# A change to a kernel

A Trainium2 kernel in Tile. Each change is traced through the code before it is run; then its result is given, and at the end why.

## The inputs

The reference program's inputs, by name, type and shape:

~~~text
x: float32 [4, 512, 256]
ctx_2048: float32 [4, 1024, 512]
mask_S_fk1: float32 [512]
mask_S_fk0: float32 [512]
L0_xattn_Wq: float32 [256, 1024]
L0_xattn_Wk: float32 [512, 1024]
L0_xattn_Wv: float32 [512, 1024]
L0_xattn_Wo: float32 [1024, 256]
L0_xattn_bo: float32 [256]
L0_xattn_token_indices_A: int32 [2]
L0_xattn_token_indices_B: int32 [2]
L1_xattn_wq: float32 [256, 256]
L1_xattn_wk: float32 [512, 64]
L1_xattn_wv: float32 [512, 64]
L1_xattn_wo: float32 [256, 256]
L1_xattn_norm_w: float32 [256]
L2_xattn_Wq: float32 [256, 1024]
L2_xattn_Wk: float32 [512, 1024]
L2_xattn_Wv: float32 [512, 1024]
L2_xattn_Wo: float32 [1024, 256]
L2_xattn_bo: float32 [256]
L2_xattn_token_indices_A: int32 [2]
L2_xattn_token_indices_B: int32 [2]
L3_xattn_Wq: float32 [256, 1024]
L3_xattn_Wk: float32 [512, 1024]
L3_xattn_Wv: float32 [512, 1024]
L3_xattn_Wo: float32 [1024, 256]
L3_xattn_bo: float32 [256]
L3_xattn_token_indices_A: int32 [2]
L3_xattn_token_indices_B: int32 [2]
~~~

## The kernel

This version passes the check below. Parts that the changes do not touch are left out, as marked.

~~~python
from contextlib import ExitStack
import concourse.bass as bass
import concourse.tile as tile
from concourse import mybir
from concourse.masks import make_identity
from concourse._compat import with_exitstack
FP = mybir.dt.float32
BF = mybir.dt.bfloat16
I32 = mybir.dt.int32
AF = mybir.ActivationFunctionType
ALU = mybir.AluOpType
AX = mybir.AxisListType
PSUM = bass.MemoryType.PSUM
P = 128
B, S, C = 4, 512, 256
T, CT = 1024, 512
NI = S // P
NT = T // P
KC = C // P
KT = CT // P
EPS = 1e-5
SUPPRESS = 20.0
class Group:
    def __init__(self, **kw):
        self.__dict__.update(kw)
        self.masked = self.l != 1
        self.rows = [slice(64 * j, 64 * (j + 1)) for j in range(2)]
        self.name = f"{self.l}_{self.b}_{self.u}"
def units(b):
    out = []
    for l in range(4):
        for u in range(8):
            out.append(
                Group(l=l, b=b, u=u, p=u, r=u // 2, h=u % 2, first=u == 0, last=u == 7)
# ... lines 35 to 46 stand in the diff
    steps = []
    for turns in zip(MASKED_TURNS, GROUPED_TURNS):
        steps.append([None if s == "." else streams[int(s)].pop(0) for s in turns])
        assert all(g is None or g.masked == (n == 0) for n, g in enumerate(steps[-1]))
    assert not any(streams)
    return steps
@with_exitstack
def kernel_body(ctx: ExitStack, tc: tile.TileContext, a: dict, out: bass.AP):
    nc = tc.nc
    def pool(name, **kw):
        return ctx.enter_context(tc.tile_pool(name=name, bufs=1, **kw))
    sb = pool("sb")
    ps = pool("ps", space=PSUM)
    def t_(shape, tag, name, bufs=1, dtype=FP):
        return sb.tile(shape, dtype, tag=tag, name=name, bufs=bufs)
    ps_all = ps.tile([P, 8, S], FP, tag="ps", name="ps")
# ... lines 63 to 69 stand in the diff
                    (n for n in range(0, 8, 2) if n in free and n + 1 in free),
                    key=lambda n: max(free[n], free[n + 1]),
# ... lines 72 to 77 stand in the diff
            self.ap = ps_all[:, at : at + width, :].rearrange("p n q -> p (n q)")
        def back(self):
# ... lines 80 to 88 stand in the diff
    ones = t_([P, P], "ones", "ones")
    nc.vector.memset(ones, 1.0)
    eps = t_([P, 1], "eps", "eps")
    nc.vector.memset(eps, EPS)
    sel = t_([P, 4, 32], "sel", "sel")
    nc.vector.tensor_copy(
        sel, ident.rearrange("p (g d) -> p g d", d=32)[:, :, 16:17].to_broadcast([P, 4, 32])
# ... lines 96 to 104 left out
    part = t_([P, 5], "part", "part")
# ... lines 106 to 117 left out
    NX = 4 * len(MASKED)
    FAR = 4.0 * T
    rank = t_([P, NX], "rank", "rank")
    key_rows = {}
    def order_keys():
        tok_i = t_([1, NX], "tok_i", "tok_i", dtype=I32)
        tok_f = t_([P, NX], "tok_f", "tok_f")
        for i, l in enumerate(MASKED):
            for j, n in enumerate("AB"):
                at = 4 * i + 2 * j
                (nc.sync, nc.scalar)[j].dma_start(
                    out=tok_i[:, at : at + 2],
                    in_=a[f"L{l}_xattn_token_indices_{n}"].rearrange("(o n) -> o n", o=1),
                )
        nc.vector.memset(tok_f, 0.0)
        nc.vector.tensor_copy(tok_f[0:1, :], tok_i)
        tok_place = Place(1)
# ... lines 135 to 141 stand in the diff
            return t.rearrange("p (j o) -> p j o", o=1).to_broadcast([P, NX, NX])
        def of_i(t):
            return t.rearrange("p (o i) -> p o i", o=1).to_broadcast([P, NX, NX])
        tok, valid, first, far = (t_([P, NX], n, n) for n in ("tok", "valid", "first", "far"))
        pos, key = t_([P, NT], "pos", "pos"), t_([P, NT], "key", "key")
        col, some = t_([P, 1], "col", "col"), t_([P, 4], "some", "some")
        before = square(0)
# ... lines 149 to 168 left out
        nc.vector.reduce_sum(rank, same, axis=AX.X)
# ... lines 170 to 180 left out
        nc.vector.reduce_sum(key, beyond, axis=AX.X)
# ... lines 182 to 187 left out
        nc.vector.scalar_tensor_tensor(
            key[:, 0:1], key[:, 0:1], some[:, 2:3], some[:, 1:2], ALU.mult, ALU.add
        )
        for b in range(B):
            key_rows[b] = t_([P, NT], f"key_rows{b}", f"key_rows{b}", dtype=I32)
            nc.vector.tensor_scalar(key_rows[b], key, float(T * b), None, ALU.add)
# ... lines 194 to 202 stand in the diff
            for n, name in enumerate(("mask_S_fk1", "mask_S_fk0")):
                nc.sync.dma_start(
                    out=m[64 * j + 3 * n : 64 * j + 3 * n + 3, :], in_=a[name].partition_broadcast(3)
                )
        nc.vector.tensor_scalar(m, m, 1.0, SUPPRESS, ALU.subtract, ALU.mult)
        total = st_tile("mask_total", (P, S))
        nc.vector.memset(total, 0.0)
        for n in range(3):
            low = st_tile(f"mask_bf{n}", (P, S)).bitcast(BF)[:, 0:S]
            nc.vector.tensor_copy(low, m)
            wide = st_tile(f"mask_wide{n}", (P, S))
            nc.vector.tensor_copy(wide, low)
            nc.vector.scalar_tensor_tensor(
                total, wide, part[:, n : n + 1], total, ALU.mult, ALU.add
            )
            if n < 2:
# ... lines 219 to 235 stand in the diff
            aug_k[l] = t_([P, P], f"aug_k{l}", f"aug_k{l}", dtype=BF)
            nc.vector.scalar_tensor_tensor(
                aug_k[l], at[1], part[:, 4:5], at[0], ALU.mult, ALU.add
# ... lines 239 to 244 left out
    xs, ctx_t = {}, {}
    x_all = t_([P, 4, KC, S], "x", "x")
    x_free, x_at = [0, 1, 2, 3], {}
    def new_state(l, b):
        x_at[l, b] = x_free.pop(0)
        xs[l, b] = x_all[:, x_at[l, b]]
# ... lines 251 to 256 stand in the diff
            if not first:
                return t_(list(shape), "stage", name)
            at_slot[0] += 1
            return st_slot(at_slot[0]).rearrange("p (i c) -> p i c", i=shape[1])
        def part_x():
            raw = raw_tile(f"xraw{b}", (P, NI, C))
            nc.sync.dma_start(out=raw, in_=a["x"][b].rearrange("(i p) c -> p i c", p=P))
            def rest():
# ... lines 265 to 267 left out
                for kc in range(KC):
                    for i in range(NI):
                        nc.tensor.transpose(
                            m[:, kc * S + i * P : kc * S + (i + 1) * P],
                            raw[:, i, kc * P : (kc + 1) * P], ident,
                        )
                return lambda: (nc.scalar.copy(x, m.rearrange("p (k q) -> p k q", q=S)), w.back())
# ... lines 275 to 281 stand in the diff
                    out=raw[:, i, :], out_offset=None,
                    in_=a["ctx_2048"].rearrange("b t c -> (b t) c"),
                    in_offset=bass.IndirectOffsetOnAxis(
# ... lines 285 to 287 left out
            def rest():
                w = Place()
                m = w.ap
                for k in range(KT):
                    for i in range(2):
                        nc.tensor.transpose(
                            m[:, (2 * k + i) * P : (2 * k + i + 1) * P],
# ... lines 295 to 332 stand in the diff
            nc.sync.dma_start(
                out=g.wq,
                in_=a[f"L{g.l}_xattn_Wq"][:, g.p * P : (g.p + 1) * P].rearrange("(k p) c -> p k c", p=P),
            )
        elif g.h == 0:
            g.wq = w_tile(g, "q1", KC, 1)
            nc.gpsimd.memset(g.wq, 0.0)
            for k in range(KC):
                nc.sync.dma_start(
                    out=g.wq[:, k, :].rearrange("p (g d) -> p g d", d=32)[:, :, 0:16],
                    in_=a["L1_xattn_wq"][k * P : (k + 1) * P, :].rearrange(
                        "p (g r d) -> p g r d", r=4, d=16
                    )[:, :, g.r, :],
# ... lines 346 to 352 stand in the diff
            nc.gpsimd.memset(g.wo, 0.0)
            for i in range(4):
# ... lines 355 to 379 stand in the diff
            g.kt = g.kts[0]
        if part == 0:
# ... lines 382 to 414 stand in the diff
        w = g.v_place
        m = w.ap
        def evacuate():
            nc.scalar.copy(g.v[:, 4 * n : 4 * n + 4, :], m.rearrange("p (t q) -> p t q", q=P))
            w.back()
            if not g.masked:
                v = g.v.rearrange("p t (g d) -> p t g d", d=32)
                nc.scalar.copy(
                    v[:, 4 * n : 4 * n + 4, :, 16:17],
                    ones[:, 0:16].rearrange("p (t g o) -> p t g o", t=4, o=1),
                )
        return evacuate
    def project_q(g):
# ... lines 428 to 449 left out
    def reciprocal_rows(out_, in_, room):
        turned = room[:, 0:S]
        short = t_([P, S // 32, 1], "short", f"short{len(turns)}")
        turns.append(0)
        nc.vector.transpose(turned, in_)
        nc.vector.reciprocal(short, turned.rearrange("p (c r) -> p c r", r=32)[:, :, 0:1])
        nc.vector.transpose(
            out_.rearrange("p (c r) -> p c r", r=32), short.to_broadcast([P, S // 32, 32])
        )
    turns = []
# ... lines 460 to 462 left out
    def rms_norm(b, room):
        x, xn, nw = xs[1, b], gq[b, "xn"], columns["L1_xattn_norm_w"]
        w = Place(1)
        m = w.ap
        for k in range(KC):
            nc.tensor.matmul(m, lhsT=ones, rhs=xn[:, k, :], start=(k == 0), stop=(k == KC - 1))
        def evacuate():
            inv = t_([P, S], "stage", f"inv{b}")
            nc.scalar.activation(inv, m, AF.Sqrt, bias=eps, scale=1.0 / C)
            w.back()
            reciprocal_rows(inv, inv, room)
            for k in range(KC):
                nc.vector.scalar_tensor_tensor(
                    xn[:, k, :], x[:, k, :], nw[:, k : k + 1], inv, ALU.mult, ALU.mult
                )
        return evacuate
    def maxima_pair(g, i):
        for odd, w in enumerate(logits_pair(g, i)):
# ... lines 481 to 485 left out
    def logits_pair(g, i):
        ws = [Place(), Place()]
        for odd in range(2):
            for j in range(2):
                rows = slice(64 * odd + 32 * j, 64 * odd + 32 * (j + 1))
# ... lines 491 to 495 left out
    def lower_queries(g):
        w = Place(1)
        m = w.ap
        for n in range(NI):
            for c in range(4):
                column = NI * (c % 2) + n
                nc.tensor.matmul(
                    m[32 * c : 32 * (c + 1), n * P : (n + 1) * P],
                    lhsT=g.mcol[:, column : column + 1].to_broadcast([P, 32]), rhs=ident,
                    start=True, stop=True,
                )
        nc.vector.scalar_tensor_tensor(g.qt, m, row16[:, 1:2], g.qt, ALU.mult, ALU.add)
        w.back()
    def exponentials_pair(g, i):
        for odd, w in enumerate(logits_pair(g, i)):
# ... lines 511 to 518 stand in the diff
            m = w.ap
            keys = slice(t * P, (t + 1) * P)
            for j in range(2):
                nc.tensor.matmul(
                    m[:, j * S : (j + 1) * S], lhsT=g.kt[g.rows[j], keys], rhs=g.qt[g.rows[j], :],
                    start=True, stop=t > 0,
                )
            if t == 0:
                for j in range(2):
                    nc.tensor.matmul(
                        m[:, j * S : (j + 1) * S], lhsT=aug_k[g.l][g.rows[j], keys],
                        rhs=aug_q[g.rows[j], :], start=False, stop=True,
                    )
            nc.scalar.copy(g.st[t], m)
            if t:
                w.back()
                top = g.mx_place.ap
# ... lines 536 to 543 stand in the diff
            for j in range(2):
                rows = g.rows[j]
                if not g.masked:
                    rows = slice(64 * g.h + 32 * j, 64 * g.h + 32 * (j + 1))
                at, first, last = rows, 0, NT - 1
                if not g.masked:
                    at = slice(64 * (t % 2) + 32 * j, 64 * (t % 2) + 32 * (j + 1))
                    first, last = t % 2, NT - 2 + t % 2
                nc.tensor.matmul(
                    g.po[at, :], lhsT=g.v[:, t, rows], rhs=g.st[t][:, j * S : (j + 1) * S],
                    start=(t == first), stop=(t == last),
                )
    def keep_even(g):
        if g.h == 0:
            gq[g.b, "o"] = t_([P, S], "o1", f"o1_{g.name}")
        nc.scalar.copy(gq[g.b, "o"][64 * g.h : 64 * (g.h + 1), :], g.po[0:64, :])
    def keep_odd(g):
        half = gq[g.b, "o"][64 * g.h : 64 * (g.h + 1), :]
        nc.vector.tensor_tensor(half, half, g.po[64:128, :], ALU.add)
        g.place.back()
    def sums_grouped(g):
        g.place = Place(1)
        g.psum = g.place.ap
        nc.tensor.matmul(
            g.psum, lhsT=sel.rearrange("p g d -> p (g d)"), rhs=gq[g.b, "o"], start=True, stop=True
        )
    def over_quarter(out_, of, op):
# ... lines 571 to 607 stand in the diff
        if t == 0:
# ... lines 609 to 622 stand in the diff
        def add(n):
            for j in range(2):
                nc.tensor.matmul(
                    g.psum[g.rows[j], :], lhsT=ones[:, 0:64], rhs=parts_of[n][:, j * S : (j + 1) * S],
                    start=(n == 0), stop=(n == NT - g.now),
                )
        for t in range(NT):
# ... lines 630 to 634 left out
            if t >= g.now:
                add(t - g.now)
        add(NT - g.now)
        g.ot = t_([P, S], "ot", f"ot_{g.name}", bufs=3)
    def running_sum(g, t):
        nc.gpsimd.tensor_tensor(g.acc, g.st[0] if t == 1 else g.acc, g.st[t], ALU.add)
    def normalise_grouped(g, room):
        g.ot = t_([P, S], "ot", f"ot_{g.name}", bufs=3)
        reciprocal_rows(g.ot, g.psum, room)
# ... lines 644 to 661 stand in the diff
        g.ot = t_([P, S], "ot", f"ot_{g.name}", bufs=3)
        nc.vector.transpose(
            g.ot.rearrange("p (c r) -> p c r", r=32), short.to_broadcast([P, S // 32, 32])
        )
    def normalise(g):
        reciprocal_sums(g)
        scale_out(g)
    def scale_out(g):
        nc.vector.tensor_tensor(g.ot, g.po, g.ot, ALU.mult)
        g.place.back()
    def project_out(g):
        x, acc = xs[g.l, g.b], xs.get((g.l + 1, g.b))
        opens = acc is None
        if opens:
            acc = new_state(g.l + 1, g.b)
# ... lines 677 to 686 left out
        def add():
            if g is masked[-1]:
                for i in range(0, NI, 2):
                    add_last(slice(i * P, (i + 2) * P))
                    store(g.b, range(i, i + 2))
                left[g.b] = -1
            elif opens and g.masked:
                bo = columns[f"L{g.l}_xattn_bo"]
                for k in range(KC):
                    nc.vector.scalar_tensor_tensor(
                        acc[:, k, :], y[:, k, :], bo[:, k : k + 1], x[:, k, :], ALU.add, ALU.add
                    )
            else:
                nc.vector.tensor_tensor(acc, y, x if opens else acc, ALU.add)
            if opens and not g.masked:
                drop_state(g.l, g.b)
            w.back()
        left[g.b] -= 1
        return add
    def store(b, blocks=range(NI)):
# ... lines 707 to 715 left out
        count = len(blocks)
# ... lines 717 to 719 left out
        if blocks[-1] == NI - 1:
            drop_state(4, b)
        w.back()
        nc.sync.dma_start(
            out=out[b].rearrange("(i p) c -> p i c", p=P)[:, blocks[0] : blocks[-1] + 1, :],
            in_=o[:, 0:count, :],
        )
    steps = order()
# ... lines 728 to 734 stand in the diff
        return masked[n] if n < len(masked) else None
    def head(g):
        return steps[step_of[1, g.b, 0]][1]
    def share(g):
        g.kt = head(g).kts[g.h]
        if g.h == 1:
            g.qt = steps[step_of[1, g.b, g.u - 1]][1].qts[1]
    parts = {}
    for b in range(B):
        first = next(g for g in masked if (g.b, g.l, g.u) == (b, 0, 0))
        for n, part_of in enumerate(load_parts(b, first.n == 0)):
            at_step = -1
# ... lines 747 to 754 stand in the diff
            done = w()
            if callable(done):
                done()
# ... lines 758 to 784 stand in the diff
    for n in range(len(steps) + 2):
        g, lam = at(n)
        follows, coming = at(n + 1)
        soon = at(n + 2)[1]
# ... lines 789 to 815 stand in the diff
        pairs = []
        def pass_events(us):
            while events and events[0][0] < us:
                events.pop(0)[1]()
        def behind_exponentials():
            pass_events(99.0)
            while late:
                late.pop(0)()
        def pair(i):
            if i == 0:
                behind_exponentials()
# ... lines 827 to 915 stand in the diff
            fill.append((1.7, lambda: project_q(follows)))
        if soon and soon.first:
# ... lines 918 to 937 stand in the diff
                pair(pairs.pop(0)[1])
                now += 1.0
                pairs = [(max(at, now + 1.6), i) for at, i in pairs]
            done = w()
            now += us
            if callable(done):
                pass_events(now)
                done()
        while pairs:
            pair(pairs.pop(0)[1])
        behind_exponentials()
        if coming and not follows:
# ... lines 950 to 962 stand in the diff
                store(b)
def kernel(**inputs):
    import numpy as _np
# ... lines 966 to 982 left out
~~~

## The check

Each version is built for the chip and then run in the instruction-level simulator with its race detector on. The run must end, and the outputs must be finite and agree with the reference within bounds. A version can fail by a data race, a semaphore race, a deadlock, NaN or inf, wrong values, a read of memory that it has not written, or a refusal by the build. The simulator fills memory that was never written with NaN and refuses most reads of bytes that still belong to an earlier tile. Tile gives a tile its slot at its first write; tiles of one tag take their slots in the order in which the code first writes them, while other ready work may be reordered; a deadlock over slots is found when the kernel is built.

## Change 1, to the kernel above

~~~diff
--- before.py
+++ after.py
@@ -35,12 +35,12 @@
             )
     return out
 MASKED_TURNS = (
-    "00000000111....1111100000000..0011111111000000000000"
-    "00111111111111111100000000..001111111100000011111111"
+    "00000000111....1111100000000..00000000111100000000111"
+    "1..111111110000111111110000..000000111111110011111111"
 )
 GROUPED_TURNS = (
-    "...........00000000....11111111....................."
-    ".....00000000........11111111......................."
+    "...........00000000.........11.111111................"
+    "00000000..................11111111..................."
 )
 def order():
     streams = [units(0) + units(2), units(1) + units(3)]
@@ -63,7 +63,7 @@
     given_back = dict.fromkeys(range(8), 0)
     returns = [0]
     class Place:
-        def __init__(self, width=2):
+        def __init__(self, width=2, beside=None):
             free = given_back
             if width == 2:
                 at = min(
@@ -72,6 +72,8 @@
                 )
             else:
                 at = min(free, key=lambda n: free[n] + (2 if n ^ 1 in free else 0))
+                if beside and beside.banks[0] ^ 1 in free:
+                    at = beside.banks[0] ^ 1
             self.banks = range(at, at + width)
             for n in self.banks:
                 del free[n]
@@ -80,9 +82,12 @@
             returns[0] += 1
             for n in self.banks:
                 given_back[n] = returns[0]
-    st_all = t_([P, 2, NT + 1, 2 * S], "st", "st")
+    st_all = t_([P, 15, 2 * S], "st", "st")
+    ACC, TOP = 12, 14
     def st_slot(n):
-        return st_all[:, n // (NT + 1), n % (NT + 1), :]
+        return st_all[:, n, :]
+    def ring(n):
+        return st_slot(n % 12)
     ctx.enter_context(tc.manual_schedule())
     ident = t_([P, P], "ident", "ident")
     make_identity(nc, ident)
@@ -135,7 +140,7 @@
         tok_all = tok_place.ap[:, 0:NX]
         nc.tensor.matmul(tok_all, lhsT=ones, rhs=tok_f, start=True, stop=True)
         def room(n, k=NX):
-            return st_slot(17)[:, n * 256 : n * 256 + k]
+            return st_slot(ACC)[:, n * 256 : n * 256 + k]
         def square(n):
             return room(n, NX * NX).rearrange("p (j i) -> p j i", i=NX)
         def of_j(t):
@@ -194,9 +199,9 @@
         nc.vector.scalar_tensor_tensor(rank, rank, 1.0, valid, ALU.add, ALU.mult)
         nc.vector.tensor_scalar(rank, rank, 1.0, None, ALU.subtract)
     def load_masks():
-        def st_tile(name, shape, _n=[8]):
+        def st_tile(name, shape, _n=[9]):
             _n[0] += 1
-            return st_slot(_n[0])[:, 0 : shape[1]]
+            return st_slot(_n[0] // 2)[:, _n[0] % 2 * S :][:, 0 : shape[1]]
         m = st_tile("mask", (P, S))
         nc.vector.memset(m, 0.0)
         for j in range(2):
@@ -219,17 +224,14 @@
                 nc.vector.tensor_tensor(m, m, wide, ALU.subtract)
         nc.vector.tensor_copy(aug_q, total)
     def make_keys():
-        key = st_slot(15)[:, 0:P]
+        key = st_slot(ACC + 1)[:, 0:P]
         nc.gpsimd.iota(
             key, pattern=[[1, P]], base=0, channel_multiplier=0, allow_small_or_imprecise_dtypes=True
         )
         for i, l in enumerate(MASKED):
             at = []
             for j in range(2):
-                t = st_slot(15 + i // 2)[:, (1 + 2 * (i % 2) + j) * P : (2 + 2 * (i % 2) + j) * P]
-                one, two = (rank[:, 4 * i + 2 * j + n : 4 * i + 2 * j + n + 1] for n in range(2))
-                nc.vector.tensor_scalar(t, key, one, None, ALU.is_equal)
-                nc.vector.scalar_tensor_tensor(t, key, two, t, ALU.is_equal, ALU.max)
+                t = st_slot(ACC + 1)[:, (1 + 2 * i + j) * P : (2 + 2 * i + j) * P]
                 at.append(t)
             nc.vector.scalar_tensor_tensor(at[0], at[1], 0.5, at[0], ALU.is_lt, ALU.mult)
             nc.vector.tensor_scalar(at[0], at[0], part[:, 3:4], None, ALU.mult)
@@ -251,6 +253,18 @@
         return xs[l, b]
     def drop_state(l, b):
         x_free.append(x_at[l, b])
+    A11, A12, S3, A22, S1, S2, S4 = range(7)
+    def of_context(b, i):
+        return ctx_t[b][:, 2 * i : 2 * i + 2, :]
+    def on_pool(out_, one, other, op):
+        nc.gpsimd.tensor_tensor(out_, one, other, op)
+    def combine_context(b):
+        x = lambda i: of_context(b, i)
+        on_pool(x(S1), x(S3), x(A22), ALU.add)
+        on_pool(x(S2), x(S1), x(A11), ALU.subtract)
+        on_pool(x(S4), x(A12), x(S2), ALU.subtract)
+    def combine_context_last(b):
+        on_pool(of_context(b, S3), of_context(b, S3), of_context(b, A11), ALU.subtract)
     def load_parts(b, first):
         at_slot = [-1]
         def raw_tile(name, shape):
@@ -275,7 +289,7 @@
             return rest
         def part_ctx(n):
             if n == 0:
-                ctx_t[b] = t_([P, KT, T], "ctx", f"ctx{b}", bufs=3)
+                ctx_t[b] = t_([P, 14, S], "ctx", f"ctx{b}", bufs=2)
             raw = raw_tile(f"craw_{b}_{n}", (P, 2, CT))
             for i in range(2):
                 nc.gpsimd.indirect_dma_start(
@@ -295,38 +309,53 @@
                             raw[:, i, k * P : (k + 1) * P], ident,
                         )
                 def evacuate():
+                    half, at = n // 2, 2 * P * (n % 2)
                     nc.scalar.copy(
-                        ctx_t[b][:, :, 2 * n * P : 2 * (n + 1) * P],
+                        ctx_t[b][:, 4 * half : 4 * half + 4, at : at + 2 * P],
                         m.rearrange("p (k q) -> p k q", q=2 * P),
                     )
                     w.back()
+                    if n == 3:
+                        combine_context(b)
+                        if not first:
+                            combine_context_last(b)
                 return evacuate
             return rest
         context = [lambda n=n: part_ctx(n) for n in range(4)]
         return [part_x] + context if first else context + [part_x]
     def w_tile(g, n, kk, bufs):
         return t_([P, kk, P], f"w{n}", f"w{n}_{g.name}", bufs=bufs)
-    def load_k(g):
-        if g.masked or g.first:
-            g.wk = load_kv(g, "k")
-    def load_kv(g, n):
-        w = w_tile(g, n, KT, 2)
-        if g.masked:
+    def load_grouped_kv(g, n):
+        w = w_tile(g, "1", KT, 1)
+        nc.gpsimd.memset(w, 0.0)
+        for k in range(KT):
             nc.sync.dma_start(
-                out=w,
-                in_=a[f"L{g.l}_xattn_W{n}"][:, g.p * P : (g.p + 1) * P].rearrange("(k p) c -> p k c", p=P),
+                out=w[:, k, :].rearrange("p (g d) -> p g d", d=32)[:, :, 0:16],
+                in_=a[f"L1_xattn_w{n}"][k * P : (k + 1) * P, :].rearrange("p (g d) -> p g d", d=16),
             )
-        else:
-            nc.gpsimd.memset(w, 0.0)
-            for k in range(KT):
-                nc.sync.dma_start(
-                    out=w[:, k, :].rearrange("p (g d) -> p g d", d=32)[:, :, 0:16],
-                    in_=a[f"L1_xattn_w{n}"][k * P : (k + 1) * P, :].rearrange("p (g d) -> p g d", d=16),
-                )
         return w
-    def load_v(g):
-        if g.masked or g.first:
-            g.wv = load_kv(g, "v")
+    def load_pair(kind, q, w=None):
+        g = masked[2 * q]
+        if w is None:
+            w = t_([P, KT, 2 * P], "w2", f"w{kind}_{g.name}")
+        nc.sync.dma_start(
+            out=w,
+            in_=a[f"L{g.l}_xattn_W{kind}"][:, g.p * P : (g.p + 2) * P].rearrange("(k p) c -> p k c", p=P),
+        )
+        weights[kind, q] = w
+    weights = {}
+    def combine_weights(kind, q):
+        w = weights[kind, q]
+        t = t_([P, 3, 2, P], "t2", f"t{kind}_{masked[2 * q].name}")
+        b11, b12, b21, b22 = (
+            w[:, 2 * i : 2 * i + 2, j * P : (j + 1) * P] for i in range(2) for j in range(2)
+        )
+        t3, t2, t4 = (t[:, i] for i in range(3))
+        on_pool(t3, b12, b22, ALU.subtract)
+        on_pool(b12, b12, b11, ALU.subtract)
+        on_pool(t2, b22, b12, ALU.subtract)
+        on_pool(t4, b21, t2, ALU.subtract)
+        weights[kind, q] = [b11, b12, b21, b22, t2, t3, t4]
     def load_q(g):
         if g.masked:
             g.wq = w_tile(g, "q", KC, 2)
@@ -346,7 +375,7 @@
                 )
     def load_o(g):
         if g.masked or g.h == 1:
-            g.wo = t_([P, C], "wo", f"wo_{g.name}", bufs=4)
+            g.wo = t_([P, C], "wo", f"wo_{g.name}", bufs=3)
         if g.masked:
             nc.sync.dma_start(out=g.wo, in_=a[f"L{g.l}_xattn_Wo"][g.p * P : (g.p + 1) * P, :])
         elif g.h == 1:
@@ -355,25 +384,83 @@
                 at = 64 * i + 16 * g.r
                 nc.sync.dma_start(out=g.wo[32 * i : 32 * i + 16, :], in_=a["L1_xattn_wo"][at : at + 16, :])
     gq = {}
-    def k_half(g, n):
-        k_part(g, n, 0)
-        return k_part(g, n, 1)
-    def k_part(g, n, part):
-        if not g.masked:
-            return k_grouped(g, n, part)
-        if n == 0 and part == 0:
+    def k_plain(g, n, w, b, j):
+        if n == 0:
             g.kt = t_([P, T], "kt", f"kt_{g.name}", bufs=2)
-        if part == 0:
-            g.k_place = Place(1)
-        w = g.k_place
-        m = w.ap
-        for k in (2 * part, 2 * part + 1):
+        place = Place(1)
+        m = place.ap
+        for k in range(KT):
             nc.tensor.matmul(
-                m, lhsT=g.wk[:, k, :], rhs=ctx_t[g.b][:, k, n * 512 : (n + 1) * 512],
+                m, lhsT=w[:, k, j * P : (j + 1) * P], rhs=ctx_t[b][:, 4 * n + k, :],
                 start=(k == 0), stop=(k == KT - 1),
             )
-        if part:
-            return lambda: (nc.scalar.copy(g.kt[:, n * 512 : (n + 1) * 512], m), w.back())
+        return lambda: (nc.scalar.copy(g.kt[:, n * 512 : (n + 1) * 512], m), place.back())
+    def pair_products(kind, q):
+        pair_of = masked[2 * q : 2 * q + 2]
+        b = pair_of[0].b
+        b11, t1, b21, b22, t2, t3, t4 = weights[kind, q]
+        at = {}
+        u2, u3 = (t_([P, S], n, f"{n}_{kind}_{pair_of[0].name}") for n in ("u2", "u3"))
+        def to(j, half):
+            g = pair_of[j]
+            return (g.kt if kind == "k" else g.vt)[:, half * S : (half + 1) * S]
+        def product(name, i, w, onto=None):
+            if onto is None:
+                at[name] = Place(1)
+            else:
+                at[name] = at.pop(onto)
+            m = at[name].ap
+            x = of_context(b, i)
+            if kind == "k":
+                for k in range(2):
+                    nc.tensor.matmul(
+                        m, lhsT=w[:, k, :], rhs=x[:, k, :], start=onto is None and k == 0, stop=k == 1
+                    )
+            else:
+                for t in range(4):
+                    cols = slice(t * P, (t + 1) * P)
+                    for k in range(2):
+                        nc.tensor.matmul(
+                            m[:, cols], lhsT=x[:, k, cols], rhs=w[:, k, :],
+                            start=onto is None and k == 0, stop=k == 1,
+                        )
+        def keep(name, out_, plus=None, sum_=None, back=False):
+            nc.scalar.copy(out_, at[name].ap)
+            if back:
+                at.pop(name).back()
+            if plus is not None:
+                on_pool(out_ if sum_ is None else sum_, out_, plus, ALU.add)
+        def p1():
+            for j, g in enumerate(pair_of):
+                if kind == "k":
+                    g.kt = t_([P, T], "kt", f"kt_{g.name}", bufs=2)
+                else:
+                    g.v = t_([P, NT, P], "v", f"v_{g.name}", bufs=2)
+                    g.vt = g.v.rearrange("p t q -> p (t q)")
+            product("1", A11, b11)
+            return lambda: keep("1", u2)
+        def p6():
+            product("6", S2, t2)
+            return lambda: keep("6", to(1, 0), plus=u2, sum_=u2, back=True)
+        def p7():
+            product("7", S3, t3)
+            return lambda: keep("7", u3, plus=u2)
+        def p2():
+            product("11", A12, b21, onto="1")
+            return lambda: keep("11", to(0, 0), back=True)
+        def p4():
+            product("21", A22, t4, onto="7")
+            return lambda: keep("21", to(0, 1), plus=u2, back=True)
+        def p5():
+            product("5", S1, t1)
+            return lambda: keep("5", to(1, 1), plus=u3)
+        def p3():
+            product("12", S4, b22, onto="5")
+            return lambda: keep("12", to(1, 0), plus=u2, back=True)
+        return [(1.75, p) for p in (p1, p6, p7, p2, p4, p5, p3)]
+    def grouped_terms(half, part):
+        blocks = ((A11,), (A12,)) if half == 0 else ((A11, S3), (A22,))
+        return [(2 * x + k, 2 * part + k) for x in blocks[part] for k in range(2)]
     def k_grouped(g, h, part):
         if h == 0 and part == 0:
             g.kts = [t_([P, T // 2], f"kt1{i}", f"kt1{i}_{g.name}") for i in range(2)]
@@ -382,33 +469,34 @@
             g.k_place = Place(1)
         w = g.k_place
         m = w.ap
-        for k in (2 * part, 2 * part + 1):
+        for half in range(2):
+            terms = grouped_terms(half, part)
             for odd in range(2):
-                nc.tensor.matmul(
-                    m[64 * odd : 64 * (odd + 1), :], lhsT=g.wk[:, k, 64 * h : 64 * (h + 1)],
-                    rhs=ctx_t[g.b][:, k, :].rearrange("p (i e q) -> p e i q", e=2, q=P)[:, odd],
-                    start=(k == 0), stop=(k == KT - 1),
-                )
+                for i, (x, k) in enumerate(terms):
+                    nc.tensor.matmul(
+                        m[64 * odd : 64 * (odd + 1), 2 * P * half : 2 * P * (half + 1)],
+                        lhsT=g.wk[:, k, 64 * h : 64 * (h + 1)],
+                        rhs=ctx_t[g.b][:, x, :].rearrange("p (i e q) -> p e i q", e=2, q=P)[:, odd],
+                        start=(part == 0 and i == 0), stop=(part == 1 and i == len(terms) - 1),
+                    )
         if part:
             return lambda: (
                 nc.scalar.activation(g.kts[h], m, AF.Identity, bias=row16[:, 0:1]), w.back()
             )
-    def v_half(g, n):
-        v_begin(g, n)
-        return v_end(g, n)
     def v_begin(g, n):
         if n == 0:
-            g.v = t_([P, NT, P], "v" if g.masked else "v1", f"v_{g.name}", bufs=2 if g.masked else 1)
+            g.v = t_([P, NT, P], "v1", f"v_{g.name}")
         g.v_place = Place(1)
         v_quarter(g, n, 0)
     def v_quarter(g, n, half):
         m = g.v_place.ap
+        terms = grouped_terms(n, 0) + grouped_terms(n, 1)
         for t in range(2 * half, 2 * half + 2):
-            for k in range(KT):
+            for i, (x, k) in enumerate(terms):
                 nc.tensor.matmul(
                     m[:, t * P : (t + 1) * P],
-                    lhsT=ctx_t[g.b][:, k, (4 * n + t) * P : (4 * n + t + 1) * P], rhs=g.wv[:, k, :],
-                    start=(k == 0), stop=(k == KT - 1),
+                    lhsT=ctx_t[g.b][:, x, t * P : (t + 1) * P], rhs=g.wv[:, k, :],
+                    start=(i == 0), stop=(i == len(terms) - 1),
                 )
     def v_end(g, n):
         v_quarter(g, n, 1)
@@ -511,8 +599,8 @@
             nc.scalar.activation(g.st[2 * i + odd], w.ap, AF.Exp)
             w.back()
     def scores(g, within):
-        g.st = [st_slot((NT + 1) * g.ring + t) for t in range(NT)]
-        g.mx = st_slot((NT + 1) * g.ring + NT)
+        g.st = [ring(NT * g.n + t) for t in range(NT)]
+        g.mx = st_slot(ACC + g.n % 2)
         g.mx_place = Place()
         for t in range(NT):
             w = Place() if t else g.mx_place
@@ -536,8 +624,8 @@
                 nc.vector.tensor_tensor(top, top, g.st[t], ALU.max)
             if t == 5:
                 within()
-    def place_out(g, width=1):
-        g.place = Place(width)
+    def place_out(g, width=1, beside=None):
+        g.place = Place(width, beside)
         g.po, g.psum = g.place.ap[:, 0:S], g.place.ap[:, S:]
     def attend(g, blocks=range(NT)):
         for t in blocks:
@@ -571,37 +659,39 @@
         nc.vector.tensor_reduce(
             out_, of.rearrange("p (b x) -> p b x", x=32), AX.X, op, apply_transpose=True
         )
-    def max_halves(g, of):
-        quarter = t_([P, 32], "quarter", f"quarter_{g.name}")
-        half = t_([64, 32], "half", f"half_{g.name}")
-        over_quarter(quarter, of, ALU.max)
-        nc.vector.tensor_tensor(half, quarter[0:64, :], quarter[64:128, :], ALU.max)
-        return half
+    def over_keys(of, op):
+        w = Place(1)
+        quarter, half = w.ap[:, 0:32], w.ap[0:64, 32:64]
+        other = t_([64, 32], "other", f"other{len(turns)}")
+        turns.append(0)
+        over_quarter(quarter, of, op)
+        nc.vector.tensor_copy(other, quarter[64:128, :])
+        nc.vector.tensor_tensor(half, quarter[0:64, :], other, op)
+        nc.vector.tensor_copy(other[0:32, :], half[32:64, :])
+        return half[0:32, :], other[0:32, :], w
     def max_columns(g):
-        half = max_halves(g, g.mx)
+        one, other, w = over_keys(g.mx, ALU.max)
         g.mcol = t_([P, 2 * NI], "mcol", f"mcol_{g.name}", bufs=3)
-        of = half.rearrange("x (c h) -> x h c", h=4)
+        one, other = (t.rearrange("x (c h) -> x h c", h=4) for t in (one, other))
         for h in range(4):
             nc.vector.tensor_tensor(
-                g.mcol[32 * h : 32 * (h + 1), :], of[0:32, h, :], of[32:64, h, :], ALU.max
+                g.mcol[32 * h : 32 * (h + 1), :], one[:, h, :], other[:, h, :], ALU.max
             )
-    def max_quarters(g):
-        half = max_halves(g, g.mx_place.ap)
-        g.every = t_([P, 2 * S // 32, 1], "every", f"every_{g.name}")
+        w.back()
+    def max_everywhere(g):
+        one, other, w = over_keys(g.mx_place.ap, ALU.max)
+        every = t_([P, 2 * S // 32, 1], "every", f"every_{g.name}")
         for h in range(4):
-            nc.vector.tensor_tensor(
-                g.every[32 * h : 32 * (h + 1), :, 0], half[0:32, :], half[32:64, :], ALU.max
-            )
-    def max_everywhere(g):
-        g.mb_place = Place()
-        g.mb = g.mb_place.ap
+            nc.vector.tensor_tensor(every[32 * h : 32 * (h + 1), :, 0], one, other, ALU.max)
+        w.back()
+        g.mb = g.mx_place.ap
         nc.vector.transpose(
-            g.mb.rearrange("p (b r) -> p b r", r=32), g.every.to_broadcast([P, 2 * S // 32, 32])
+            g.mb.rearrange("p (b r) -> p b r", r=32), every.to_broadcast([P, 2 * S // 32, 32])
         )
     def subtract(g, t):
         nc.vector.tensor_tensor(g.st[t], g.st[t], g.mb, ALU.subtract)
         if t == NT - 1:
-            g.mb_place.back()
+            g.mx_place.back()
     def exponentials(g, t):
         st = g.st[t]
         nc.scalar.activation(st, st, AF.Exp)
@@ -609,14 +699,10 @@
             return
         g.acc = g.mx
         if t < g.now:
-            running_sum(g, t)
-    def sums(g):
-        for j in range(2):
-            nc.tensor.matmul(
-                g.psum[g.rows[j], :], lhsT=ones[:, 0:64], rhs=g.acc[:, j * S : (j + 1) * S],
-                start=True, stop=True,
-            )
-        g.ot = t_([P, S], "ot", f"ot_{g.name}", bufs=3)
+            if t < 3:
+                running_sum(g, t)
+            else:
+                summed.append(lambda: running_sum(g, t))
     def attend_last(g):
         place_out(g, 2)
         parts_of = [g.st[t] for t in range(g.now, NT)] + [g.acc]
@@ -644,18 +730,12 @@
         nc.vector.tensor_tensor(g.ot, gq[g.b, "o"], g.ot, ALU.mult)
         g.place.back()
     def reciprocal_sums(g):
-        w = Place(1)
-        quarter, half = w.ap[:, 0:32], w.ap[0:64, 32:64]
-        other = t_([64, 32], "other", f"other_{g.name}")
+        one, other, w = over_keys(g.acc, ALU.add)
         short = t_([P, S // 32, 1], "short", f"short_{g.name}")
-        over_quarter(quarter, g.acc, ALU.add)
-        nc.vector.tensor_copy(other, quarter[64:128, :])
-        nc.vector.tensor_tensor(half, quarter[0:64, :], other, ALU.add)
-        nc.vector.tensor_copy(other[0:32, :], half[32:64, :])
         for h in range(4):
             cols = slice(h // 2 * S // 32, (h // 2 + 1) * S // 32)
             nc.vector.tensor_tensor(
-                short[32 * h : 32 * (h + 1), :, 0], half[0:32, cols], other[0:32, cols], ALU.add
+                short[32 * h : 32 * (h + 1), :, 0], one[:, cols], other[:, cols], ALU.add
             )
         w.back()
         nc.vector.reciprocal(short, short)
@@ -728,7 +808,7 @@
     masked = [g for g, _ in steps if g]
     step_of = {(g.l, g.b, g.u): n for n, both in enumerate(steps) for g in both if g}
     for n, g in enumerate(masked):
-        g.n, g.ring = n, n % 2
+        g.n = n
     def at(n):
         return steps[n] if 0 <= n < len(steps) else (None, None)
     def masked_at(n):
@@ -747,8 +827,8 @@
             if first.n:
                 before = masked[first.n - 2]
                 at_step = step_of[before.l, before.b, before.u] - 5 + n
-                if n == 4 and b > 1:
-                    at_step = step_of[3, b - 2, 7] - 1
+                if b > 1:
+                    at_step = step_of[3, b - 2, 7] + (n if n < 4 else -1)
             parts.setdefault(at_step, []).append(part_of)
     def run(items):
         for _, w in items:
@@ -758,27 +838,27 @@
     order_keys()
     rests = [p() for p in parts[-1]]
     g0, g1 = masked[0:2]
-    load_k(g0)
-    load_v(g0)
+    load_pair("k", 0, st_slot(TOP).rearrange("p (k c) -> p k c", c=2 * P))
     load_q(g0)
-    load_k(g1)
+    load_pair("v", 0)
     load_masks()
     make_keys()
+    first_k = weights["k", 0]
     rests[1:1] = [lambda: project_q(g0)]
-    rests[4:4] = [lambda: k_half(g0, 0)]
-    for w in rests + [lambda: k_half(g0, 1)]:
+    rests[4:4] = [lambda j=j: k_plain(masked[j], 0, first_k, g0.b, j) for j in range(2)]
+    for w in rests + [lambda: k_plain(g0, 1, first_k, g0.b, 0)]:
         w()()
-    load_k(masked[2])
-    load_v(g1)
     load_q(g1)
     for l in (0, 2, 3):
         load_column(f"L{l}_xattn_bo")
     load_column("L1_xattn_norm_w")
     def keys(of):
-        return [(1.7, lambda h=h, part=part: k_part(of, h, part)) for h in range(2) for part in range(2)]
+        return [(1.7, lambda h=h, part=part: k_grouped(of, h, part)) for h in range(2) for part in range(2)]
     def values(of):
         return [(1.8, lambda h=h, part=part: part(of, h)) for h in range(2) for part in (v_begin, v_end)]
+    summed = []
     attended = None
+    attended_last = None
     count = 0
     ready = []
     left = {b: 32 - 4 for b in range(B)}
@@ -789,27 +869,6 @@
         g1, attended = attended, g
         count += 1 if g else 0
         rests = [p() for p in parts.get(n, ())] if n >= 0 else []
-        def load_masked():
-            if g and masked_at(g.n + 3):
-                load_k(masked_at(g.n + 3))
-            if g and masked_at(g.n + 2):
-                load_q(masked_at(g.n + 2))
-            if g:
-                load_o(g)
-            if g and masked_at(g.n + 2):
-                load_v(masked_at(g.n + 2))
-        def load_grouped():
-            third = at(n + 3)[1]
-            if third and third.first:
-                load_k(third)
-            if third and third.h == 0:
-                load_q(third)
-            if soon and soon.first:
-                load_v(soon)
-            if coming:
-                load_o(coming)
-        if n > 0:
-            load_masked()
         outs, ready = ready, []
         events = []
         late = []
@@ -827,89 +886,106 @@
             maxima_pair(coming, i)
             if i == NT // 2 - 1:
                 max_columns(coming)
+        kind, q = None, None
+        if g:
+            kind, q = ("k", g.n // 2 + 1) if g.n % 2 else ("v", g.n // 2)
+            if 2 * q >= len(masked):
+                kind = None
+            if masked_at(g.n + 2):
+                load_q(masked_at(g.n + 2))
+            if kind and n > 0:
+                load_pair(kind, q)
+        if g1:
+            load_o(g1)
+        for w in summed[:3]:
+            w()
+        if kind:
+            combine_weights(kind, q)
+        for w in summed[3:]:
+            w()
+        summed.clear()
+        if attended_last:
+            normalise(attended_last)
+            outs = [attended_last] + outs
+        attended_last = g1
         if coming:
             share(coming)
-            coming.mx = st_slot((NT + 1) * (count % 2) + NT)
+            coming.mx = st_slot(TOP)
         if lam:
-            lam.st = [st_slot((NT + 1) * ((count if g else count + 1) % 2) + t) for t in range(NT)]
+            lam.st = [ring(NT * count + t % 4) for t in range(NT)]
+            lam.v = head(lam).v
         queries = []
         for each in (follows, coming if coming and coming.first else None, soon):
             if each and each.masked and not (each.l and each.u == 0):
                 queries.append(each)
             elif each and not each.masked and each.h == 0 and (each is coming or not each.first):
                 queries.append(each)
+        fill = [(1.7, lambda each=each: project_q(each)) for each in queries]
+        of_outs = [(1.8, lambda each=each: project_out(each)) for each in outs]
+        outs = []
+        fill = fill + of_outs if lam else of_outs + fill
+        if g1 and (g or lam):
+            place_out(g1)
         if g:
-            g.now = NT if masked_at(g.n + 1) else 4
+            g.now = NT if masked_at(g.n + 1) else 3
+            if g1:
+                attend(g1, range(0, 4))
             scores(g, lambda: lower_queries(lam) if lam else None)
-        ending = n >= len(steps) - 2
-        if g1 and (g or lam):
-            place_out(g1, 2 if ending else 1)
-        if g:
-            max_quarters(g)
-            if not lam:
-                g.mx_place.back()
-                max_everywhere(g)
+            max_everywhere(g)
         if lam:
-            if g1:
-                reciprocal_sums(g1)
+            if g:
+                for t in range(4):
+                    subtract(g, t)
             for i in range(NT // 2):
                 if g1:
-                    attend(g1, range(2 * i, 2 * i + 2))
+                    blocks = range(4, 8) if g else range(NT)
+                    attend(g1, blocks[2 * i : 2 * i + 2])
                 if coming and not g:
                     pair(i)
                 exponentials_pair(lam, i)
-                if i == 0 and g:
-                    g.mx_place.back()
-                if not g:
-                    if i == 1 and outs:
-                        project_out(outs.pop(0))()
-                    if i == 2 and queries:
-                        project_q(queries.pop(0))()
-            if g1:
-                scale_out(g1)
-                ready.append(g1)
-            if g:
-                max_everywhere(g)
+                if i:
+                    if fill and (i > 1 or g):
+                        run([fill.pop(0)])
+                    if i == 1:
+                        place_out(lam, 1, g1.place if g1 else None)
+                    attend(lam, range(2 * i - 2, 2 * i))
+            if fill:
+                run([fill.pop(0)])
+            attend(lam, range(6, 8))
+            keep_even(lam)
+            late.append(lambda: keep_odd(lam))
         elif g1 and g:
-            attend(g1)
-            if not ending:
-                late.append(lambda: normalise(g1))
+            attend(g1, range(4, 8))
         elif g1:
             attend_last(g1)
-            adds = [project_out(each) for each in outs]
-            outs = []
+            adds = [w() for _, w in fill]
+            fill = []
             reciprocal_rows(g1.ot, g1.psum, g1.mx)
             scale_out(g1)
             for add in adds:
                 add()
+            ready.append(g1)
+            attended_last = None
         if n == 0:
-            run(values(g))
+            run([(3.4, lambda: k_plain(masked[1], 1, first_k, g.b, 1))])
+            combine_context_last(g.b)
         if g:
             for t in range(NT):
-                events.append((0.7 + 1.2 * t, lambda t=t: subtract(g, t)))
-                events.append((3.3 + 1.22 * t, lambda t=t: exponentials(g, t)))
+                if not lam:
+                    events.append((2.0 + 1.2 * t, lambda t=t: subtract(g, t)))
+                elif t > 3:
+                    events.append((0.0, lambda t=t: subtract(g, t)))
+                events.append(
+                    ((0.2 + 1.06 * t if lam else 6.3 + 1.22 * t), lambda t=t: exponentials(g, t))
+                )
             events.sort(key=lambda e: e[0])
         if coming and (g or not lam):
-            pairs += [((12.0 if lam else 11.0 if g else 0.0) + 2.5 * i, i) for i in range(NT // 2)]
-        fill = [(1.8, lambda each=each: project_out(each)) for each in outs]
-        outs = []
-        of_queries = [(1.7, lambda each=each: project_q(each)) for each in queries]
-        if lam:
-            fill[0:0] = of_queries[0:1]
-            fill += of_queries[1:]
-        else:
-            fill += of_queries
-        if lam:
-            def attend_grouped():
-                lam.v = head(lam).v
-                place_out(lam)
-                attend(lam)
-                return lambda: keep_even(lam)
-            fill.append((3.6, attend_grouped))
-            late.append(lambda: keep_odd(lam))
-        kk = masked[1:3] if n == 0 else [masked_at(g.n + 2)] if g else []
-        for of in kk:
-            fill += keys(of) if of else []
+            pairs += [((6.5 if lam else 13.5 if g else 0.0) + 2.5 * i, i) for i in range(NT // 2)]
+        if kind:
+            made = pair_products(kind, q)
+            if len(fill) > 1 and not lam and not coming:
+                made[-1:-1] = [fill.pop()]
+            fill += made
         if soon and soon.first:
             fill += keys(soon)
         if follows and follows.l and follows.u == 0:
@@ -918,20 +994,11 @@
             def norm():
                 behind_exponentials()
                 norm_square(soon.b)
-                return rms_norm(soon.b, st_slot((NT + 1) * (count % 2) + NT))
+                return rms_norm(soon.b, st_slot(TOP))
             fill.append((1.7, norm))
         fill += [(1.0, rest) for rest in rests]
         if coming and coming.first:
             fill += values(coming)
-        if g and masked_at(g.n + 1):
-            fill += values(masked[g.n + 1])
-        if g1 and g and ending:
-            def by_products():
-                sums(g1)
-                return lambda: late.append(
-                    lambda: (reciprocal_rows(g1.ot, g1.psum, g1.mx), scale_out(g1))
-                )
-            fill.append((0.9, by_products))
         now = 0.0
         for us, w in fill:
             while pairs and pairs[0][0] <= now:
@@ -950,13 +1017,17 @@
             lower_queries(coming)
         if lam and lam.h == 1:
             sums_grouped(lam)
-            normalise_grouped(lam, st_slot((NT + 1) * (count % 2) + NT))
+            normalise_grouped(lam, st_slot(TOP))
             ready.append(lam)
-        if g1 and g1 not in ready:
-            ready.append(g1)
-        if n == 0:
-            load_masked()
-        load_grouped()
+        third = at(n + 3)[1]
+        if third and third.first:
+            third.wk = load_grouped_kv(third, "k")
+        if third and third.h == 0:
+            load_q(third)
+        if soon and soon.first:
+            soon.wv = load_grouped_kv(soon, "v")
+        if coming:
+            load_o(coming)
         for b in range(B):
             if left[b] == 0:
                 left[b] = -1
~~~

### Trace

1. The diff in order:
   - `MASKED_TURNS`, `GROUPED_TURNS`: step order, now longer strings.
   - `Place(..., beside)`: choice of one PSUM bank.
   - `st_all`: 15 slots of 2*S, `ACC, TOP = 12, 14`, `ring(n)` modulo 12.
   - `room`: scratch moves to slot 12.
   - `load_masks`: half slots starting from counter 9.
   - `make_keys`: `key` and `t` move to slot 13, and three lines go.
   - `combine_context`, `combine_context_last`: sums of context blocks on GpSimd, tag `ctx` [P, 14, S] with bufs 2.
   - `part_ctx` evacuation: block layout, then the sums.
   - `load_grouped_kv`, `load_pair`, `combine_weights`: tags `w1`, `w2`, `t2`.
   - `wo`: 3 bufs.
   - `k_plain`, `pair_products`, `grouped_terms`, `k_grouped`, `v_begin`, `v_quarter`: products and their banks, tags `u2`, `u3`.
   - `scores`, `place_out`, `over_keys`, `max_columns`, `max_everywhere`, `subtract`, `exponentials`, `reciprocal_sums`: rings and small PSUM scratch.
   - Main loop: load times, fill order, deferred `summed` sums, `third` and `soon` loads.

2. Turn strings. Row one of the masked string is 8+3+4+5+8+2+8+4+8+3 = 53 characters. Row two is 1+2+8+4+8+4+2+6+8+2+8 = 53. The grouped rows are 11+8+9+2+1+6+16 = 53 and 8+18+8+19 = 53. Both strings have 106, so `zip` drops nothing. Masked zeros: 8+8+8+8 in row one and 4+4+6+2 in row two, 48. Masked ones: 15 and 33, 48. Grouped holds 16 of each. Each stream has 2*32 = 64 units, so `assert not any(streams)` holds. Stream 0 takes 8 masked units at steps 0 to 7, then 8 grouped at 11 to 18, then masked again from 20, as the `masked == (n == 0)` assert needs.

3. Do the pairs `masked[2*q]`, `masked[2*q+1]` share a context and a layer? Runs of ones 3 then 5 put units 2 and 3 of stream 1 next to each other in `masked`, the gap holding only None. Later runs 3 then 1 behave alike. Every run boundary between the streams falls on an even count of masked units. The pairing holds.

4. Slots at the start. Raw tiles of the first batch use `at_slot` 0 to 4. Mask tiles count 10 to 17, so `_n // 2` gives slots 5 to 8, and the second half starts at `S`, width 512. `room(n)` stays in slot 12 at `n * 256`. The first K weights use slot 14, 4*256 = 1024 columns, which fits. Slot 13 is left to `make_keys` alone. `max_everywhere` and `g.mx` reach slot 13 only from masked unit 1 on, long after.

5. `make_keys`, traced line by line. `key = st_slot(ACC + 1)[:, 0:P]` is slot 13, columns 0 to 127, and `nc.gpsimd.iota` writes those. For i = 0, j = 0 `t` is columns 128 to 255; j = 1 gives 256 to 383. For i = 1: 384 to 511 and 512 to 639. For i = 2: 640 to 767 and 768 to 895. All stay inside 1024.

6. Who writes these bytes? In the old code `nc.vector.tensor_scalar(t, key, one, None, ALU.is_equal)` wrote `t`, and the following `scalar_tensor_tensor(t, key, two, t, ALU.is_equal, ALU.max)` completed it. Both lines carry a minus, and so does the line making `one, two`. The new loop body is the slice and `at.append(t)`. No other printed line writes `t` under that name, and `rank`, which fed it, has no reader left in the printed code.

7. Could other code have filled slot 13, columns 128 to 895, by then? Before `make_keys()` the calls are `order_keys`, the first parts, `load_pair("k", 0, ...)`, `load_q`, `load_pair("v", 0)` in tag `w2`, and `load_masks`. Step 4 puts them in slots 0 to 8, 12 and 14. The lines left out in `order_keys` work through `room`, which is bounded to slot 12. `st_all` is one tile, already written in part, so a slot check on the whole tile need not object at build.

8. The first reader is `nc.vector.scalar_tensor_tensor(at[0], at[1], 0.5, at[0], ALU.is_lt, ALU.mult)`. Its operands are two never-written ranges, which the simulator has filled with NaN. The compare of NaN with 0.5 gives 0 or 1, and either times NaN is NaN. `at[0]` is NaN. The next lines multiply it by `part[:, 3:4]`, and `aug_k[l] = at[1] * part[:, 4:5] + at[0]` is NaN in all 128 columns for all three masked layers.

9. Where it goes: `scores` at t = 0 adds `aug_k[g.l][g.rows[j], keys]` times `aug_q` onto the bank with `start=False`. Every logit of block 0 then becomes NaN, its exponentials follow, and the outputs too. Nothing masks it.

10. Remaining places. `over_keys` keeps at most one PSUM tensor input per VectorE instruction: `half` takes `quarter[0:64]` from PSUM and `other` from SBUF. The Trainium skill's PSUM page requires that. `on_pool` operands are all SBUF: context blocks, weights, `u2`, `u3`, `kt`, `vt`; the PSUM bank is read by `nc.scalar.copy` first. GpSimd stays off PSUM.

11. `pair_products` products: `p1` opens bank "1" and `p2` continues it with `start` False. `keep("1", u2)` does not give the bank back, so the bank is still held. `p7` to `p4` and `p5` to `p3` do the same. The V form opens column by column, finishing each before the next; the later group adds with all bits of its columns set only if the clears of neighbours do not matter. The PSUM page says a `first_mm` clears the bits of the whole bank × quadrants. In `p1` for V, t = 1 to 3 each start in that bank, so columns of t = 0 have clear bits when `p2` adds with `start=False`, and would be overwritten. Whether the builder's `start` maps exactly so is a further possible fault; it comes later than step 8.

12. Space: `st` falls from 18 to 15 slots of 4096 bytes. `ctx` goes from 3*16384 to 2*28672 bytes, up 8192, against 12288 freed. `w2` needs 4096 and `t2` 3072 bytes, and the old K and V weight buffers are gone. No refusal shows.

13. Weighing: step 8 is met on every schedule, at the start, and no line closes it. The possible overwrite in step 11 comes after. The cause is a read of never-written bytes, and since SBUF is filled with NaN it should surface as NaN in the key augmentation. The forecast is NaN on the way, with a reported unwritten read as the near alternative.

Verdict before the run: it produces NaN or inf (chance of passing: 2 in 100).

### Result

The version read memory that it had not written, or went out of bounds.

~~~text
RuntimeError: Attempt to read data for sbuf tensor st_62 (id: 6) accessed memory that's uninitialized
~~~

## Why change 1 failed

Another version passed the same check. Against the failing version (the hunks that bear on the fault; 4 others are left out):

~~~diff
--- before.py
+++ after.py
@@ -232,6 +232,9 @@
             at = []
             for j in range(2):
                 t = st_slot(ACC + 1)[:, (1 + 2 * i + j) * P : (2 + 2 * i + j) * P]
+                one, two = (rank[:, 4 * i + 2 * j + n : 4 * i + 2 * j + n + 1] for n in range(2))
+                nc.vector.tensor_scalar(t, key, one, None, ALU.is_equal)
+                nc.vector.scalar_tensor_tensor(t, key, two, t, ALU.is_equal, ALU.max)
                 at.append(t)
             nc.vector.scalar_tensor_tensor(at[0], at[1], 0.5, at[0], ALU.is_lt, ALU.mult)
             nc.vector.tensor_scalar(at[0], at[0], part[:, 3:4], None, ALU.mult)
@@ -399,37 +402,31 @@
         pair_of = masked[2 * q : 2 * q + 2]
         b = pair_of[0].b
         b11, t1, b21, b22, t2, t3, t4 = weights[kind, q]
-        at = {}
         u2, u3 = (t_([P, S], n, f"{n}_{kind}_{pair_of[0].name}") for n in ("u2", "u3"))
         def to(j, half):
             g = pair_of[j]
             return (g.kt if kind == "k" else g.vt)[:, half * S : (half + 1) * S]
-        def product(name, i, w, onto=None):
-            if onto is None:
-                at[name] = Place(1)
-            else:
-                at[name] = at.pop(onto)
-            m = at[name].ap
+        def product(i, w, out_, then):
+            place = Place(1)
+            m = place.ap
             x = of_context(b, i)
             if kind == "k":
                 for k in range(2):
-                    nc.tensor.matmul(
-                        m, lhsT=w[:, k, :], rhs=x[:, k, :], start=onto is None and k == 0, stop=k == 1
-                    )
+                    nc.tensor.matmul(m, lhsT=w[:, k, :], rhs=x[:, k, :], start=k == 0, stop=k == 1)
             else:
                 for t in range(4):
                     cols = slice(t * P, (t + 1) * P)
                     for k in range(2):
                         nc.tensor.matmul(
-                            m[:, cols], lhsT=x[:, k, cols], rhs=w[:, k, :],
-                            start=onto is None and k == 0, stop=k == 1,
+                            m[:, cols], lhsT=x[:, k, cols], rhs=w[:, k, :], start=k == 0, stop=k == 1
                         )
-        def keep(name, out_, plus=None, sum_=None, back=False):
-            nc.scalar.copy(out_, at[name].ap)
-            if back:
-                at.pop(name).back()
-            if plus is not None:
-                on_pool(out_ if sum_ is None else sum_, out_, plus, ALU.add)
+            def done():
+                nc.scalar.copy(out_, m)
+                place.back()
+                then()
+            return done
+        def add(one, other):
+            on_pool(one, one, other, ALU.add)
         def p1():
             for j, g in enumerate(pair_of):
                 if kind == "k":
@@ -477,7 +469,8 @@
                         m[64 * odd : 64 * (odd + 1), 2 * P * half : 2 * P * (half + 1)],
                         lhsT=g.wk[:, k, 64 * h : 64 * (h + 1)],
                         rhs=ctx_t[g.b][:, x, :].rearrange("p (i e q) -> p e i q", e=2, q=P)[:, odd],
-                        start=(part == 0 and i == 0), stop=(part == 1 and i == len(terms) - 1),
+                        start=(part == 0 and half == 0 and i == 0),
+                        stop=(part == 1 and half == 1 and i == len(terms) - 1),
                     )
         if part:
             return lambda: (
~~~

The deciding lines are in `make_keys`. The change moves the slice to `t = st_slot(ACC + 1)[:, (1 + 2 * i + j) * P : (2 + 2 * i + j) * P]` but removes the lines that made `one, two`, wrote `t` with `ALU.is_equal` and completed it with `ALU.max`. Only `key`, columns 0 to 127 of slot 13, is written, by `nc.gpsimd.iota`. The six ranges of `t` cover columns 128 to 895, and no printed line writes them before this call's reads. The first printed reader is `nc.vector.scalar_tensor_tensor(at[0], at[1], 0.5, at[0], ALU.is_lt, ALU.mult)`, over columns 128 to 383. The message names tensor `st_62` and "uninitialized", which fits; the exact instruction is likely, since the message names none.

The rule, that a version fails by reading memory it has not written, comes from the check's text, and the message applies it. The restored three lines write every `t` from `key` and `rank` before that read. They cure the fault, because each `t` is then written before it is read, and the token ranks reach `aug_k` again.

A chip would be harmed too (not run): by the code, `aug_k` would be formed from leftover SBUF bytes instead of the ranks, so the masked layers would add wrong terms to block 0 of the logits.

The trace in hindsight. The cause was right, but the forecast was not: it named NaN, while the run stopped at the unwritten read. Steps 5 to 8 decided the cause. Step 13, "should surface as NaN", is false: the message reports the read itself, so the NaN results of step 8 and the path of step 9 were not reached. Step 4, "`max_everywhere` and `g.mx` reach slot 13", is false for the first: it works on `g.mx_place.ap` in PSUM. Step 6, "has no reader left", is false: `order_keys` still reads `rank` while updating it. Steps 4 and 7 bound `room` partly on left-out lines.

Step 11's second fault, not run, is absent from the passing version, where each product has its own `Place(1)`. The trace missed a like restart in `k_grouped`, also repaired. Build space is settled.

To carry over. When a change moves scratch tiles to another slot, check for each moved slice that the lines writing it survived beside the slice, before its first read. When two column ranges of one PSUM bank accumulate across calls, check which matmuls carry `start`.
